# A change to a kernel

A Trainium2 kernel in raw Bass. Each change is traced through the code before it is run; then its result is given, and at the end why.

## The inputs

From the reference program:

~~~python
kernel_name = 'mk_vit_tower_d1_tok_img1024_r4_0c5a11'
~~~

The reference program's inputs, by name, type and shape:

~~~text
x: float32 [16, 3, 96, 96]
L0_tok_weight: float32 [256, 768]
L0_tok_class_token: float32 [1, 1, 256]
L0_tok_pos_embedding: float32 [1, 1, 256]
L0_attn_Wqkv: float32 [256, 768]
L0_attn_Wout: float32 [256, 256]
L0_attn_bout: float32 [256]
L0_ffn_w_q: float32 [256, 512]
L0_ffn_w_k: float32 [256, 512]
L0_ffn_w_gate: float32 [256, 64]
L0_ffn_value_experts: float32 [8, 8, 256, 64]
L0_ffn_output_experts: float32 [8, 8, 64, 256]
~~~

## The kernel

This version passes the check below. Parts that the changes do not touch are left out, as marked.

~~~python
from contextlib import ExitStack
import numpy as np
import concourse.bass as bass
from concourse import mybir
from concourse.alu_op_type import AluOpType as ALU
ACT = mybir.ActivationFunctionType
AX = mybir.AxisListType.X
F32 = mybir.dt.float32
F32R = mybir.dt.float32r
BF16 = mybir.dt.bfloat16
U8 = mybir.dt.uint8
P = 128
# ... lines 13 to 15 left out
S = NPATCH + 1
SE = S + S % 2
D = 256
KC = D // P
DIN = PATCH * PATCH * CH
DC = DIN // P
T = B * S
GI = 3
G = -(-B // GI)
R = GI * S
RL = -(-R // 16) * 16
TP = G * R
NT = -(-T // P)
HALF = T // 2
# ... lines 30 to 33 left out
JP = 4
RT = 2
JS = JP // RT
# ... lines 37 to 39 left out
NH2, DH2, NE = 8, 64, 8
C2 = NH2 // 2
QR = DH2 + S
# ... lines 43 to 55 left out
for _n, _k in (("ident", 128), ("cos", S), ("sin", S), ("par", 4 + JS), ("ahead", S), ("cbias", S),
# ... lines 57 to 60 left out
def shape_constants():
# ... lines 62 to 65 left out
    put("ident", np.eye(P, dtype=np.float32))
# ... lines 67 to 71 left out
    scale2 = DH2 ** -0.5
    put("par", np.stack([(r // DH1) % 2 == 0, (r // DH1) % 2 == 1, (r < DH2) * scale2, (r >= DH2) * scale2]
                    + [r // 32 % JS == j for j in range(JS)], 1))
    k2 = np.arange(S)
    key = r % DH2
    put("ahead", np.where(key[:, None] > k2[None, :], -BIG, 0.0).astype(np.float32))
    put("cbias", np.where((k2[None, :] > (r % DH2)[:, None]) & (r % DH2 < S)[:, None], -BIG, 0.0).astype(np.float32))
    put("blk2", ((key < S)[:, None] & ((r // DH2)[:, None] == np.arange(32)[None, :] // DH1)).astype(np.float32))
    put("blk", np.concatenate([(t * P + r)[:, None] // S == t * P // S + np.arange(TI_MAX)[None, :]
                               for t in range(NT)], 1).astype(np.float32))
    put("rank", np.tile(np.arange(NE, 0, -1, dtype=np.float32), (P, 1)))
    rows = np.zeros((3, 2 * R), np.float32)
    rows[0, :R] = 1.0
    rows[1, :R] = np.arange(R) % S == 0
    rows[2, R:] = 1.0
    put("rowsel", rows)
    put("hsel", (np.arange(NH2 * NE)[:, None] // NE == np.arange(NH2)[None, :]).astype(np.float32))
    return c
def bcast(ap, axis, n):
    v = ap.unsqueeze(axis)
    shape = list(v.shape)
    shape[axis] = n
    return v.to_broadcast(shape)
def vit_block(nc, x, tokw, vecs, consts, wqkv, wout, w2, ve, oe, mask_rows, out):
    with ExitStack() as ctx:
        def sem(name):
            return ctx.enter_context(nc.semaphore(name))
        def sbuf(stack, name, shape, dt=F32, side="left"):
            return stack.enter_context(nc.sbuf_tensor(name, shape, dt, side=side))
        cst = sbuf(ctx, "cst", [P, NCONST])
        ident_bf = sbuf(ctx, "ident_bf", [P, P], BF16)
        gate_sel = sbuf(ctx, "gate_sel", [NH2 * NE, NH2, DH2], F32R)
        ones = sbuf(ctx, "ones", [P, P])
        half_neg = sbuf(ctx, "half_neg", [P, GI])
        h = sbuf(ctx, "h", [R, G, D])
        W2C = 2 * NH2 * DH2 + NH2 * NE
        w2s = ExitStack()
        w2hi = sbuf(w2s, "w2hi", [P, KC, W2C], F32R, "right")
        w2lo = sbuf(w2s, "w2lo", [P, KC, W2C], F32R, "right")
        NVR = 2
        veraw = sbuf(ctx, "veraw", [P, NVR, KC, NH2 * DH2])
        vehi = sbuf(ctx, "vehi", [P, NVR, KC, NH2 * DH2], F32R)
        velo = sbuf(ctx, "velo", [P, NVR, KC, NH2 * DH2], F32R)
        stat6 = sbuf(ctx, "stat6", [R, 2, 6])
        mv = sbuf(ctx, "mv", [R, 2, G, 2])
        lnv = sbuf(ctx, "lnv", [R, 2, G])
        rstd = sbuf(ctx, "rstd", [R, 2, G])
        xhat = sbuf(ctx, "xhat", [R, 2, D])
        first = ExitStack()
        proj = ExitStack()
        wqhi = sbuf(proj, "wqhi", [P, NW, KC, D], F32R, "right")
        wqlo = sbuf(proj, "wqlo", [P, NW, KC, D], F32R, "right")
        x1hi = sbuf(proj, "x1hi", [P, KC, B, DH2], F32R, "right")
        x1lo = sbuf(proj, "x1lo", [P, KC, B, DH2], F32R, "right")
        wo = sbuf(first, "wo", [P, KC, D])
        biasb = sbuf(first, "biasb", [R, 2, D])
        kun = sbuf(first, "kun", [P, KC, B, QR])
        krot = sbuf(first, "krot", [P, KC, B, QR])
        w2raw = sbuf(first, "w2raw", [P, KC, W2C])
        vblk = sbuf(first, "vblk", [QR, B, PAIRS, 2, DH1])
        tok = ExitStack()
        xp = sbuf(tok, "xp", [RL, G, DIN])
        sqjunk = sbuf(tok, "sqjunk", [R, 2, DIN])
        NQB = 3
        qb = sbuf(tok, "qb", [R, NQB, DIN], BF16)
        NQT = 4
        qT = sbuf(tok, "qT", [P, NQT, DC, R + 1], BF16)
        tw = sbuf(tok, "tw", [P, DC * D])
        tern = sbuf(tok, "tern", [P, DC * D], BF16)
        vrow = sbuf(tok, "vrow", [3, D])
        wqraw = sbuf(tok, "wqraw", [P, NW, KC, D])
        small = sbuf(tok, "small", [P, 8])
        amax = sbuf(tok, "amax", [R, G])
        ssq = sbuf(tok, "ssq", [R, G])
        msq = sbuf(tok, "msq", [R, G])
        rrms = sbuf(tok, "rrms", [R, G])
        amc = sbuf(tok, "amc", [R, G])
        iam = sbuf(tok, "iam", [R, G])
        qsc = sbuf(tok, "qsc", [R, G])
        dqs = sbuf(tok, "dqs", [R, G])
        tok.close()
        ropet = sbuf(first, "ropet", [P, 2, 2, QH])
        ropex = sbuf(first, "ropex", [P, 2, QH])
        keys_bf = sbuf(first, "keys_bf", [P, 2, DH2], BF16)
        ahead_bf = sbuf(first, "ahead_bf", [P, 2 * KC * JS, S], BF16)
        partner = sbuf(first, "partner", [P, 2, QH])
        qun = sbuf(first, "qun", [P, KC, B, JS, S])
        qrot = sbuf(first, "qrot", [P, KC, B, JS, S])
        rden = sbuf(proj, "rden", [P, UN * S], F32, "right")
        yT = sbuf(proj, "yT", [P, KC, TP], F32, "right")
        ed = sbuf(proj, "ed", [QR, RT, KC, BI, JS, S], F32, "right")
        en = sbuf(proj, "en", [QR, 2, 2, RT, KC, 2, JS, S], F32, "right")
        proj.close()
        first.close()
        last = ctx
        v2 = sbuf(last, "v2", [P, NT, NH2, DH2])
        x2hi = sbuf(ctx, "x2hi", [P, KC, TP], F32R)
        x2lo = sbuf(ctx, "x2lo", [P, KC, TP], F32R)
        h1T = sbuf(last, "h1T", [P, KC, TP])
        ez = sbuf(last, "ez", [P, NT, NH2 * NE])
        gate = sbuf(last, "gate", [P, NT, NH2, NE])
        gtop = sbuf(last, "gtop", [P, NT, NH2])
        geq = sbuf(last, "geq", [P, 2, NH2, NE])
        grk = sbuf(last, "grk", [P, 2, NH2])
        onehot = sbuf(last, "onehot", [P, NT, NH2, NE], U8)
        gm = sbuf(last, "gm", [P, NT, NH2, NE])
        gmThi = sbuf(last, "gmThi", [NH2 * NE, T], F32R)
        gmTlo = sbuf(last, "gmTlo", [NH2 * NE, T], F32R)
# ... lines 180 to 208 left out
        ps = ctx.enter_context(nc.psum_tensor("ps", [P, 8, 512], F32))
        x_in = [sem(f"x_in{g}") for g in range(G)]
        tokw_in, ident_in, const_in, vec_in, wqkv_in, w2_in, wout_in = (
            sem(n) for n in ("tokw_in", "ident_in", "const_in", "vec_in", "wqkv_in", "w2_in", "wout_in"))
# ... lines 213 to 217 left out
        names = """pool_setup ident_ready bias_ps bias_sb wabs tot_ps wscale clip_t tern_pre tern_ready sq_done msq_ready rrms_ready
            qpar dqs_ready amaxed yround_ready qb_ready qT_ps proj_ps h0_ready lnv_ready rstd_ready xhat_ready x1T_ps x1hi_ready
            x1lo_ready apart_zero keys_zero vblk_zero wqhi_ready wqlo_ready w2hi_ready w2lo_ready act_read rope_t proj1_ps qT2_sb
            s_ps exp_ready ahead_ready pv_ps den_ps rden_ready yT_ready yT_pad op_ps h0b_ready h1_ready x2T_ps x2hi_ready
# ... lines 222 to 224 left out
        sm = {n: sem(n) for n in names}
        def cols(name, rows=P):
            a, b = _C[name]
            return cst[0:rows, a:b]
# ... lines 229 to 238 left out
        PJ = qk_set(0, 0) + qk_set(0, 1) + [("v", m, 0, 0) for m in range(NV // 2)] + qk_set(1, 0)
# ... lines 240 to 255 left out
        QKT = [slice(0, FRONT), slice(FRONT, T)]
# ... lines 257 to 259 left out
        OP_AFTER = [2, 2, 3, 3, NB, NB]
        DENB = [5, 7, 5, 5]
        D_ORDER = [("pv", NB - 1), ("den", NB - 1), ("out", 2), ("out", 3), ("turn", 0), ("turn", 1), ("out", 4),
                   ("qk", 0), ("qk", 1), ("out", 5), ("qk", 2), ("qk", 3), ("turn", 2), ("qk", 4), ("qk", 5),
                   ("turn", 3), ("qk", 6), ("qk", 7), ("gate", 0), ("turn", 4), ("gate", 1), ("turn", 5),
                   ("gate", 2), ("gate", 3), ("qk", 8), ("qk", 9), ("gate", 4)]
        D_ORDER += [("qk", n) for n in range(10, 2 * NQ2)]
        GATES = [range(t, min(t + 2, NT)) for t in range(0, NT, 2)]
        LAST = (NE - 1) * NT
        JOBS = [(e, t, 0, NH2) for e in range(NE - 1) for t in range(NT)]
        JOBS += [(NE - 1, t, k, k + NH2 // 2) for k in (0, NH2 // 2) for t in range(NT)]
        NJ = len(JOBS)
        JBANK = [4 + n % 4 for n in range(NJ)]
        JPREV = [max([m for m in range(n) if JBANK[m] == JBANK[n]], default=-1) for n in range(NJ)]
        OE_EARLY = [NT * (NVR + 1) + 3, NT * (NVR + 2) + 3, LAST - 1]
        SOFT = [NT - 1 + NT * g for g in range(G)]
        LAG_MAX, LAG_SUM, LAG_TURN = 1, 4, 8
        TILE_G = [TI[t][-1] // GI for t in range(NT)]
        def soft_at(n, lag):
            return [g for g in range(G) if SOFT[g] + lag == n]
        def turn_at(n):
# ... lines 281 to 287 stand in the diff
        block = ctx.enter_context(nc.Block())
        @block.sync
        def _(sp):
            def x_load(g):
                sp.dma_start(xp[:, g, :], x[g]).then_inc(x_in[g], 16)
            x_load(0)
            sp.dma_start(cst[:, 0:P], consts[:, 0:P]).then_inc(ident_in, 16)
            x_load(1)
            sp.dma_start(tw[:], tokw).then_inc(tokw_in, 16)
            x_load(2)
            x_load(3)
            sp.dma_start(cst[:, P:], consts[:, P:]).then_inc(const_in, 16)
            sp.dma_start(vrow[:], vecs).then_inc(vec_in, 16)
            x_load(4)
            x_load(5)
            sp.dma_start(wqraw[:], wqkv).then_inc(wqkv_in, 16)
            sp.dma_start(w2raw[:], w2).then_inc(w2_in, 16)
            sp.dma_start(wo[:], wout).then_inc(wout_in, 16)
            for e in range(NVR):
                sp.dma_start(veraw[:, e], ve[e]).then_inc(ve_in[e], 16)
            def ve_load(e):
# ... lines 309 to 317 left out
            def mask_load(w):
# ... lines 319 to 321 left out
                for p_ in range(2):
                    r0 = (2 * c + p_) * NE + e
                    sp.dma_start(maskb[p_ * DH2:(p_ + 1) * DH2, w % NMR],
                                 bcast(mask_rows[r0:r0 + MEU], 0, DH2)).then_inc(mask_in[w % NMR], 16)
# ... lines 326 to 352 left out
        def _(pool):
            pool.memset(half_neg[:], -0.5).then_inc(sm["pool_setup"], 1)
            pool.memset(vblk[:].rearrange("p i h a b -> p (i h a b)"), 0.0).then_inc(sm["vblk_zero"], 1)
            pool.memset(kun[:, :, :, S:DH2], 0.0).then_inc(sm["keys_zero"], 1)
# ... lines 357 to 361 left out
            for g in range(G):
                pool.wait_ge(sm["sq_done"], g + 1)
                s_ = slice(g, g + 1)
                pool.tensor_scalar(msq[:, s_], ssq[:, s_], 1.0 / DIN, 1e-6, ALU.mult, ALU.add).then_inc(sm["msq_ready"], 1)
                pool.wait_ge(sm["msq_ready"], g + 1)
                pool.tensor_tensor(rrms[:, s_], msq[:, s_], half_neg[0:R, 0:1], ALU.pow).then_inc(sm["rrms_ready"], 1)
                if g == 0:
                    pool.memset(krot[:, :, :, S:DH2], 0.0).then_inc(sm["keys_zero"], 1)
                    pool.memset(ones[:], 1.0).then_inc(sm["pool_setup"], 1)
                elif g == 1:
                    for apart in (x1hi, x1lo):
                        pool.memset(apart[:, :, :, S:].bitcast(F32), 0.0).then_inc(sm["apart_zero"], 1)
            pool.wait_ge(const_in, 16)
            pool.tensor_copy(gate_sel[:], bcast(cols("hsel", NH2 * NE), 2, DH2)).then_inc(sm["pool_setup"], 1)
            def w2_lo(n):
                pool.wait_ge(sm["w2hi_ready"], n + 1)
                part = slice(n % 2 * W2C // 2, (n % 2 + 1) * W2C // 2)
                pool.tensor_tensor(w2lo[:, n // 2, part], w2raw[:, n // 2, part], w2hi[:, n // 2, part].bitcast(F32),
                                   ALU.subtract).then_inc(sm["w2lo_ready"], 1)
            def rstd_of(which, g):
                pool.wait_ge(sm["lnv_ready"], which * G + g + 1)
                pool.tensor_tensor(rstd[:, which, g:g + 1], lnv[:, which, g:g + 1], half_neg[0:R, 0:1],
                                   ALU.pow).then_inc(sm["rstd_ready"], 1)
            rstd_of(0, 0)
            rstd_of(0, 1)
            for g in range(G - 1):
                if g < NW:
                    pool.wait_ge(sm["xhat_ready"], g + 1)
# ... lines 390 to 401 stand in the diff
                pool.wait_ge(sm["vehi_ready"], e + 1)
                pool.tensor_tensor(velo[:, e % NVR], veraw[:, e % NVR], vehi[:, e % NVR].bitcast(F32),
                                   ALU.subtract).then_inc(sm["velo_ready"], 1)
            for g in range(EARLY):
                rstd_of(1, g)
            pool.wait_ge(sm["xhat_ready"], G + EARLY)
            ve_lo(0)
            for g in range(EARLY, G):
                rstd_of(1, g)
            pool.wait_ge(sm["x2lo_ready"], G)
            ve_lo(1)
            def less_max(g):
                k, n = g % 2, C2 * images(g)
                pool.wait_ge(sm["sc_ready"], g + 1)
                pool.tensor_tensor(sc[:, k, 0:n], sc[:, k, 0:n], bcast(mx2[:, k, 0:n], 2, S),
                                   ALU.subtract).then_inc(sm["sub_ready"], 1)
            def probabilities(g):
                k, ni = g % 2, images(g)
                n = C2 * ni
                pool.wait_ge(sm["rs_ready"], g + 1)
                pool.tensor_tensor(prob[:, :, g * R:g * R + ni * S].rearrange("p c (i s) -> p c i s", s=S),
                                   pe2[:, k, 0:n].rearrange("p (c i) s -> p c i s", c=C2),
                                   bcast(rs2[:, k, 0:n].rearrange("p (c i) -> p c i", c=C2), 3, S),
                                   ALU.mult).then_inc(sm["p2_ready"], 1)
# ... lines 426 to 429 left out
            for n in range(NJ):
# ... lines 431 to 438 left out
                if n >= LAST:
                    e, t, h0, h1 = JOBS[n]
                    m, hs = TROWS[t], slice(h0, h1)
                    pool.wait_ge(sm["sel_ready"], n - NT + 1)
                    pool.tensor_tensor(v2[0:m, t, hs], v2[0:m, t, hs], bcast(gtop[0:m, t, hs], 2, DH2),
                                       ALU.mult).then_inc(sm["v2_ready"], 1)
        @block.scalar
        def _(act):
            def square(g):
# ... lines 448 to 450 left out
                act.activation(sqjunk[:, g % 2], xp[0:R, g], ACT.Square,
                               accum_out=ssq[:, g:g + 1]).then_inc(sm["sq_done"], 1)
            def round_up(g):
                act.wait_ge(sm["qpar"], g + 1)
                act.activation(xp[0:R, g], xp[0:R, g], ACT.Copy, bias=ROUND,
                               scale=qsc[:, g:g + 1]).then_inc(sm["yround_ready"], 1)
            def quantised_T(g):
                act.wait_ge(sm["qT_ps"], g + 1)
                if g >= NQT:
                    act.wait_ge(sm["proj_ps"], g - NQT + 1)
                src = ps[:, g % 2, :].bitcast(BF16)[:, 0:DC * (R + 1)].rearrange("p (c t) -> p c t", c=DC)
                act.activation(qT[:, g % NQT, :, 0:R], src[:, :, 0:R], ACT.Copy).then_inc(sm["qT2_sb"], 1)
# ... lines 463 to 471 left out
            def w2_hi(n):
                part = slice(n % 2 * W2C // 2, (n % 2 + 1) * W2C // 2)
                act.wait_ge(w2_in, 16)
                act.activation(w2hi[:, n // 2, part], w2raw[:, n // 2, part], ACT.Copy).then_inc(sm["w2hi_ready"], 1)
            def proj_read(n):
                what, a, c, kind = PJ[n]
                act.wait_ge(sm["proj1_ps"], n + 1)
                if what == "qk":
                    if n == 0:
                        act.wait_ge(sm["qb_ready"], G)
                    im = slice(a * B // 2, (a + 1) * B // 2)
                    src = ps[:, PJB[n], 0:QH].rearrange("p (i s) -> p i s", s=SE)[:, :, 0:S]
                    for j in range(2):
                        dst = kun[:, c, im, DH2 * j:DH2 * j + S] if kind else qun[:, c, im, j]
                        ins = act.activation(dst, src, ACT.Copy, scale=cols("par")[:, (0 if kind else 4) + j:][:, 0:1])
                else:
                    if a == 0:
                        act.wait_ge(sm["vblk_zero"], 1)
                    for ii in range(2):
                        src = ps[DH2 * ii:DH2 * ii + S, PJB[n], :].rearrange("p (i a x) -> p i a x", a=2, x=P)
                        for p_ in range(2):
                            dst = vblk[DH2 * p_:DH2 * p_ + S, NVI * a + ii:NVI * (a + 1):2, :, p_]
                            ins = act.activation(dst, src[:, :, p_].rearrange("p i (h d) -> p i h d", d=DH1), ACT.Copy)
                ins.then_inc(sm["act_read"], 1)
            def bias_rows():
                act.wait_ge(sm["bias_ps"], 1)
                act.activation(biasb[:], ps[0:R, 7, :].rearrange("p (a d) -> p a d", a=2),
                               ACT.Copy).then_inc(sm["bias_sb"], 1)
            square(0)
            round_up(0)
# ... lines 502 to 507 stand in the diff
            square(4)
# ... lines 509 to 520 stand in the diff
            wq_hi(1)
            quantised_T(5)
            x1_hi(0)
            wq_hi(2)
            x1_hi(1)
            for g in range(2, G):
                x1_hi(g)
                w2_hi(g - 2)
            def exps(b, kind):
                if kind == 0 and b >= 2:
                    act.wait_ge(sm["pv_ps"], b - 1)
                if kind == 1 and b >= 1:
                    act.wait_ge(sm["den_ps"], b)
                for t in range(2):
                    act.wait_ge(sm["s_ps"], 2 * unit(b, kind) + t + 1)
                    src = ps[0:QR, 2 * t:2 * t + 2, 0:KC * 2 * JS * S]
                    if kind == 0:
                        dst = en[:, b % 2, t].rearrange("p r c i j s -> p r (c i j s)")
                    else:
                        src = src.rearrange("p r (c x) -> p r c x", c=KC)
                        dst = ed[:, :, :, 2 * t:2 * t + 2].rearrange("p r c i j s -> p r c (i j s)")
# ... lines 542 to 569 left out
            def qk2_evac(n):
# ... lines 571 to 576 left out
                else:
                    act.activation(q2[:, c, col], src, ACT.Copy, scale=DH2 ** -0.5).then_inc(sm["qk2_ready"], 1)
            for kind, n in D_ORDER:
                if kind == "turn":
                    x2_hi(n)
                elif kind == "gate":
                    exp_gate(n)
                elif kind == "qk":
# ... lines 585 to 599 left out
            def spread_p(t):
# ... lines 601 to 603 left out
                for j in range(len(TI[t])):
                    ins = act.activation(ptb[0:m, t, :, j], src, ACT.Copy,
                                         scale=cols("blk", m)[:, t * TI_MAX + j:t * TI_MAX + j + 1])
# ... lines 607 to 640 left out
        def _(dve):
# ... lines 642 to 646 left out
            def absmax(g):
                dve.wait_ge(x_in[g], 16)
                dve.tensor_reduce(amax[:, g:g + 1], xp[0:R, g], AX, ALU.max,
                                  apply_absolute_value=True).then_inc(sm["amaxed"], 1)
            def quant_scales(groups):
                def each(op):
                    for g in groups:
                        op(slice(g, g + 1)).then_inc(sm["qchain"], 1)
                    count["qchain"] = count.get("qchain", 0) + len(groups)
                    dve.wait_ge(sm["qchain"], count["qchain"])
                dve.wait_ge(sm["rrms_ready"], groups[-1] + 1)
                dve.wait_ge(sm["amaxed"], groups[-1] + 1)
                each(lambda s_: dve.tensor_scalar(amc[:, s_], amax[:, s_], rrms[:, s_], Q_EPS, ALU.mult, ALU.max))
                each(lambda s_: dve.reciprocal(iam[:, s_], amc[:, s_]))
                for g in groups:
                    s_ = slice(g, g + 1)
                    dve.scalar_tensor_tensor(out=qsc[:, s_], in0=rrms[:, s_], scalar=127.0, in1=iam[:, s_],
                                             op0=ALU.mult, op1=ALU.mult).then_inc(sm["qpar"], 1)
            def quantised(g):
                dve.wait_ge(sm["yround_ready"], g + 1)
                if g >= NQB:
                    dve.wait_ge(sm["qT_ps"], g - NQB + 1)
                dve.tensor_scalar(qb[:, g % NQB], xp[0:R, g], ROUND, 127.0, ALU.subtract,
                                  ALU.min).then_inc(sm["qb_ready"], 1)
            def ln_stats(which, g):
                step("lnchain", dve.bn_stats(stat6[:, which], h[:, g]))
                step("lnchain", dve.bn_aggr(mv[:, which, g], stat6[:, which]))
                dve.tensor_scalar(lnv[:, which, g:g + 1], mv[:, which, g, 1:2], 1e-5, None,
                                  ALU.add).then_inc(sm["lnv_ready"], 1)
            def ln_apply(which, g):
                n = which * G + g
                dve.wait_ge(sm["rstd_ready"], n + 1)
                if g >= 2:
                    dve.wait_ge(sm["x2T_ps" if which else "x1T_ps"], g - 1)
                dve.tensor_scalar(xhat[:, g % 2], h[:, g], mv[:, which, g, 0:1], rstd[:, which, g:g + 1],
                                  ALU.subtract, ALU.mult).then_inc(sm["xhat_ready"], 1)
            def embed(g):
                dve.wait_ge(sm["proj_ps"], g + 1)
# ... lines 685 to 690 stand in the diff
                ln_stats(0, g)
            def x1_lo(g):
                dve.wait_ge(sm["x1hi_ready"], g + 1)
                n = images(g)
# ... lines 695 to 727 stand in the diff
            ln_apply(0, 0)
            embed(2)
            ln_apply(0, 1)
            x1_lo(0)
            embed(3)
            ln_apply(0, 2)
            x1_lo(1)
            embed(4)
            ln_apply(0, 3)
            x1_lo(2)
            embed(5)
            ln_apply(0, 4)
            x1_lo(3)
            ln_apply(0, 5)
            x1_lo(4)
            x1_lo(5)
            def rope(r):
                hf, c = r // KC, r % KC
                im = slice(hf * B // 2, (hf + 1) * B // 2)
                def by_image(a):
                    return a.rearrange("p k (i s) -> p k i s", s=SE)[:, :, :, 0:S]
                def many(ins):
                    ins.then_inc(sm["rope_t"], 1)
                    count["rope_t"] = count.get("rope_t", 0) + 1
                cos, sin = (bcast(bcast(cols(t), 1, B // 2), 1, 2) for t in ("cos", "sin"))
                n = PJ.index(("qk", hf, c, 0))
                own = ps[:, PJB[n]:PJB[n] + 2, 0:QH]
                tmp, part = by_image(ropet[:, r % 2]), by_image(ropex[:])
                dve.wait_ge(sm["act_read"], act_reads(n + 1))
                many(dve.stream_shuffle(partner[:], own, [i ^ 1 for i in range(32)]))
                step("rope_t", dve.tensor_tensor(tmp, by_image(own), cos, ALU.mult))
                step("rope_t", dve.tensor_tensor(part, by_image(partner[:]), sin, ALU.mult))
                step("rope_t", dve.tensor_tensor(tmp, tmp, part, ALU.add))
                for j in range(2):
                    many(dve.tensor_scalar(qrot[:, c, im, j], tmp[:, 0], cols("par")[:, 4 + j:5 + j], None, ALU.mult))
# ... lines 763 to 776 stand in the diff
            rope(1)
            rope(2)
            rope(3)
            dve.wait_ge(sm["proj1_ps"], NPJ)
            dve.memset(yT[:, :, T:TP], 0.0).then_inc(sm["yT_pad"], 1)
            def denominators(b):
                if b:
                    dve.wait_ge(sm["yT_ready"], b)
                dve.wait_ge(sm["den_ps"], b + 1)
                dve.reciprocal(rden[:], ps[:, DENB[b], 0:UN * S]).then_inc(sm["rden_ready"], 1)
            def normalise(b):
                dve.wait_ge(sm["rden_ready"], b + 1)
                dve.wait_ge(sm["pv_ps"], b + 1)
                dve.tensor_tensor(yT[:, :, b * BI * S:(b + 1) * BI * S],
                                  ps[:, 4 + 2 * (b % 2), 0:UN * S].rearrange("p (c t) -> p c t", c=KC),
                                  rden[:].rearrange("p (c t) -> p c t", c=KC), ALU.mult).then_inc(sm["yT_ready"], 1)
            denominators(0)
            normalise(0)
            denominators(1)
            normalise(1)
            denominators(2)
            normalise(2)
            def residual(g):
                dve.wait_ge(sm["op_ps"], g // 2 * 2 + 2)
                dve.wait_ge(sm["h0b_ready"], g + 1)
                step("h1_ready", dve.tensor_tensor(
                    h[:, g], h[:, g], ps[0:R, OPB[g][0], OPB[g][1]:OPB[g][1] + D], ALU.add))
                ln_stats(1, g)
            def x2_lo(g):
                dve.wait_ge(sm["x2hi_ready"], g + 1)
                tc = slice(g * R, (g + 1) * R)
# ... lines 808 to 829 left out
            def gates(tiles):
                m, n, w = TROWS[tiles[0]], len(tiles), slice(tiles[0], tiles[-1] + 1)
# ... lines 832 to 835 left out
                top, first = gtop[0:m, w].rearrange("p t h -> p (t h)"), grk[0:m, 0:n].rearrange("p t h -> p (t h)")
                step("gchain", dve.tensor_scalar(z, z, 1.0, None, ALU.add))
                step("gchain", dve.reciprocal(gt.rearrange("p a b -> p (a b)"), z.rearrange("p t x -> p (t x)")))
                step("gchain", dve.tensor_reduce(top, gt, AX, ALU.max))
                step("gchain", dve.tensor_tensor(eq, gt, bcast(top, 2, NE), ALU.is_equal))
                step("gchain", dve.tensor_tensor(eq, eq, bcast(cols("rank", m), 1, n * NH2), ALU.mult))
                step("gchain", dve.tensor_reduce(first, eq, AX, ALU.max))
                step("gchain", dve.tensor_tensor(hot, eq, bcast(first, 2, NE), ALU.is_equal))
                dve.tensor_tensor(heads(gm[0:m, w]), hot, gt, ALU.mult).then_inc(sm["gm_ready"], 1)
            def row_max(g):
# ... lines 846 to 849 left out
                for p_ in range(2):
                    rows = slice(DH2 * p_, DH2 * p_ + S)
                    src = ps[rows, 2 + p_, 0:n * S].rearrange("p (u s) -> p u s", s=S)
                    step("schain", dve.tensor_tensor(sc[rows, k, 0:n], src, bcast(cols("cbias")[rows], 1, n), ALU.add))
                dve.tensor_reduce(mx2[:, k, 0:n], sc[:, k, 0:n], AX, ALU.max).then_inc(sm["sc_ready"], 1)
            def row_sum(g):
# ... lines 856 to 859 left out
                step("schain", dve.tensor_reduce(sm2[:, k, 0:n], pe2[:, k, 0:n], AX, ALU.add))
                dve.reciprocal(rs2[:, k, 0:n], sm2[:, k, 0:n]).then_inc(sm["rs_ready"], 1)
            def gate_halves(t):
                dve.wait_ge(sm["gmThi_ready"], t + 1)
                tc, m = slice(t * P, t * P + TROWS[t]), TROWS[t]
# ... lines 865 to 868 left out
            def select(n):
# ... lines 870 to 876 left out
                dve.copy_predicated(v2[0:m, t, h0:h1], bcast(onehot[0:m, t, h0:h1, e], 2, DH2),
                                    ps[0:m, JBANK[n], 0:(h1 - h0) * DH2].rearrange("p (a b) -> p a b", b=DH2)).then_inc(
                    sm["sel_ready"], 1)
            def first_chunk(hf):
                col = slice(hf * HALF, (hf + 1) * HALF)
# ... lines 882 to 884 left out
                step("oT_hi", dve.tensor_tensor(ot[:, col], ps[:, 2 + hf, 0:HALF], gateb[:, 0, col], ALU.mult))
                step("oT_hi", dve.tensor_copy(oT[:, 0, 0, col], ot[:, col]))
                dve.wait_ge(mask_in[0], 32)
                dve.tensor_tensor(gx[:, 0, 0, hf], maskb[:, 0, 0, col], oT[:, 0, 0, col].bitcast(F32),
                                  ALU.mult).then_inc(sm["g_ready"], 1)
                step("oT_hi", dve.tensor_tensor(oT[:, 0, 1, col], ot[:, col], oT[:, 0, 0, col].bitcast(F32), ALU.subtract))
                dve.tensor_tensor(gx[:, 0, 1, hf], maskb[:, 0, 0, col], oT[:, 0, 1, col].bitcast(F32),
                                  ALU.mult).then_inc(sm["glo_ready" if hf else "g0_ready"], 1)
# ... lines 893 to 913 left out
            for k in range(1, C2 * NE):
                c, w = k // NE, k // MEU
                if k % NE == PV_AT + 3 and c + 1 < C2:
                    o = PVB[c + 1]
                    dve.wait_ge(sm["pv2_ps"], c + 1)
                    dve.tensor_tensor(by_half(ot[:]), ps[:, o:o + 2, 0:HALF], by_half(gateb[:, c + 1]),
                                      ALU.mult).then_inc(sm["ot_ready"], 1)
# ... lines 921 to 932 left out
                dve.tensor_tensor(gx[:, k % NGR].rearrange("p a b t -> p a (b t)"),
                                  bcast(maskb[:, w % NMR, k % MEU], 1, 2), oT[:, c % 2].bitcast(F32),
                                  ALU.mult).then_inc(sm["glo_ready"], 1)
            for m in range(KC):
                for hf in range(2):
                    dve.wait_ge(sm["acc_done"], 2 * m + hf + 1)
                    dve.tensor_tensor(yo[:, m, hf], ps[:, 2 * m + hf, 0:HALF], h1T[:, m, hf * HALF:(hf + 1) * HALF],
                                      ALU.add).then_inc(sm["out_ready"], 1)
        @block.tensor
        def _(pe):
            def bias_job():
                pe.wait_ge(const_in, 16)
                pe.wait_ge(vec_in, 16)
                for a in range(2):
                    ins = pe.matmul(ps[0:R, 7, a * D:(a + 1) * D], cols("rowsel", 3)[:, a * R:(a + 1) * R], vrow[:],
                                    start=True, stop=True)
                ins.then_inc(sm["bias_ps"], 1)
            def total_job():
                pe.wait_ge(sm["pool_setup"], 2)
                pe.wait_ge(sm["wabs"], 1)
                pe.matmul(ps[:, 6, 0:1], ones[:], small[:, 0:1], start=True, stop=True).then_inc(sm["tot_ps"], 1)
# ... lines 954 to 966 left out
            def embed(g):
                qT_there(g)
                if g == 0:
                    pe.wait_ge(sm["tern_ready"], 1)
                if g >= 2:
                    pe.wait_ge(sm["h0_ready"], g - 1)
                for c in range(DC):
                    ins = pe.matmul(ps[0:R, 2 + g % 2, 0:D], qT[:, g % NQT, c, 0:R], tern[:, c * D:(c + 1) * D],
                                    start=(c == 0), stop=(c == DC - 1))
                ins.then_inc(sm["proj_ps"], 1)
            def turn_x(g):
                pe.wait_ge(sm["xhat_ready"], g + 1)
                if g >= 2:
                    pe.wait_ge(sm["x1lo_ready"], g - 1)
# ... lines 981 to 988 left out
            def proj_job(n):
                what, a, c, kind = PJ[n]
                pe.wait_ge(sm["x1lo_ready"], GI if n < NEARLY else G)
                pe.wait_ge(sm["wqlo_ready"], kind + 1 if what == "qk" else NW)
                if PJPREV[n] >= 0:
                    bank_free(PJPREV[n])
                elif PJB[n] >= 6:
                    pe.wait_ge(sm["bias_sb"], 1)
                elif PJB[n] >= 4:
                    pe.wait_ge(sm["x1lo_ready"], G)
                elif PJB[n] >= 2:
                    pe.wait_ge(sm["h0_ready"], G)
                else:
                    qT_there(G - 1)
                if what == "qk":
                    for k in range(KC):
                        wb, im, col = kind, slice(a * B // 2, (a + 1) * B // 2), slice(c * P, (c + 1) * P)
                        ins = split3(pe, ps[:, PJB[n], 0:QH].rearrange("p (i s) -> p i s", s=SE),
                                     wqhi[:, wb, k, col], wqlo[:, wb, k, col],
                                     x1hi[:, k, im, 0:SE], x1lo[:, k, im, 0:SE], k == 0, k == KC - 1)
                else:
                    pe.wait_ge(sm["apart_zero"], 2)
                    for ii in range(NVI // 2):
                        i = NVI * a + 2 * ii
                        for k in range(KC):
                            xh, xl = (x[:, k, i:i + 2].rearrange("p i s -> p (i s)")[:, 0:QR] for x in (x1hi, x1lo))
# ... lines 1015 to 1020 stand in the diff
                elif what == "total":
# ... lines 1022 to 1027 stand in the diff
                    turn_x(n)
                else:
                    proj_job(n)
            for n in range(NSTART, NPJ - 2):
                proj_job(n)
            def scores(b, kind):
                late = b * BI * 2 // B + 1
                u = unit(b, kind)
                if kind:
                    pe.wait_ge(sm["keys_zero"], 1)
                    pe.wait_ge(sm["act_read"], act_reads(PJ.index(("qk", late - 1, KC - 1, 1))))
                else:
                    pe.wait_ge(sm["keys_zero"], 2)
                    pe.wait_ge(sm["ahead_ready"], 2 + RT)
                    pe.wait_ge(sm["rope_t"], RSTEPS * KC * late)
                if u == 0:
                    bank_free(NEARLY - 1)
                for t in range(2):
                    if u:
                        pe.wait_ge(sm["exp_ready"], 2 * u + t - 1)
                    if kind == 0:
                        for r in range(RT):
                            rows = slice(r * P // RT, r * P // RT + S)
                            pe.matmul(ps[0:QR, 2 * t + r, 0:2 * KC * JS * S],
                                      keys_bf[rows].rearrange("p a k -> p (a k)")[:, 0:QR],
                                      ahead_bf[rows].rearrange("p u s -> p (u s)"), start=True, stop=False)
                    for ii in range(2):
                        i = b * BI + 2 * t + ii
                        for c in range(KC):
                            o = (c * 2 + ii) * JS * S
                            for r in range(RT):
                                rows = slice(r * P // RT, (r + 1) * P // RT)
                                key = (kun if kind else krot)[rows, c, i]
                                qry = (qun if kind else qrot)[rows, c, i].rearrange("p a b -> p (a b)")
                                ins = pe.matmul(ps[0:QR, 2 * t + r, o:o + JS * S], key, qry, start=kind == 1,
                                                stop=kind == 1 or (ii, c) == (1, KC - 1))
                    ins.then_inc(sm["s_ps"], 1)
            def attend(b):
# ... lines 1066 to 1069 left out
                for ii in range(BI):
                    if ii % 2 == 0:
                        pe.wait_ge(sm["exp_ready"], 2 * unit(b, 0) + ii // 2 + 1)
                    for c in range(KC):
                        u = c * BI + ii
                        for j in range(JP):
                            vv = vblk[:, b * BI + ii, c * JP + j].rearrange("p a b -> p (a b)")
                            ins = pe.matmul(ps[32 * j:32 * j + 32, 4 + 2 * (b % 2), u * S:(u + 1) * S], vv,
                                            en[:, b % 2, ii // 2, j // JS, c, ii % 2, j % JS], start=True, stop=True)
                ins.then_inc(sm["pv_ps"], 1)
            def denominators(b):
# ... lines 1081 to 1087 left out
                for j in range(JP):
                    ins = pe.matmul(ps[32 * j:32 * j + 32, DENB[b], 0:UN * S], cols("blk2", QR),
                                    ed[:, j // JS, :, :, j % JS], start=True, stop=True)
                ins.then_inc(sm["den_ps"], 1)
            def out_proj(g):
                if g == 0:
                    pe.wait_ge(wout_in, 16)
                elif g == G - 1:
# ... lines 1096 to 1133 left out
            NQ = NH2 * DH2
            def gate_job(t):
# ... lines 1136 to 1140 left out
                tc = slice(t * P, t * P + TROWS[t])
# ... lines 1142 to 1145 left out
            def qk2_job(n):
# ... lines 1147 to 1150 left out
                elif QKB[n] == 7:
                    pe.wait_ge(sm["h1_ready"], EARLY)
                elif QKB[n] < 2:
                    pe.wait_ge(sm["exp_ready"], 4 * NB)
                elif QKB[n] == 4:
                    pe.wait_ge(sm["h1_ready"], 2 * EARLY)
                elif QKB[n] == 5:
# ... lines 1158 to 1168 left out
            for kind, n in D_ORDER:
                if kind == "turn":
                    turn_x2(n)
                elif kind == "gate":
                    gate_job(n)
                elif kind == "out":
                    out_proj(n)
                elif kind == "pv":
                    attend(n)
                elif kind == "den":
# ... lines 1179 to 1181 left out
            def value_job(n):
# ... lines 1183 to 1186 left out
                elif before < NT:
# ... lines 1188 to 1192 left out
                tc, f = slice(t * P, t * P + TROWS[t]), slice(h0 * DH2, h1 * DH2)
                for k in range(KC):
                    ins = split3(pe, ps[0:TROWS[t], JBANK[n], 0:(h1 - h0) * DH2], x2hi[:, k, tc], x2lo[:, k, tc],
# ... lines 1196 to 1206 left out
            def gate_rows(n):
# ... lines 1208 to 1213 left out
                rows, col = gate_sel[:, 2 * c:2 * c + 2].rearrange("p a b -> p (a b)"), slice(hf * HALF, (hf + 1) * HALF)
                pe.matmul(ps[:, hf, 0:HALF], rows, gmTlo[:, col], start=True, stop=False)
                pe.matmul(ps[:, hf, 0:HALF], rows, gmThi[:, col], start=False, stop=True).then_inc(sm["gateb_ps"], 1)
            def scores2(g):
# ... lines 1218 to 1223 left out
                for c in range(C2):
                    for ii in range(ni):
                        i = g * GI + ii
                        tc = slice(i * S, (i + 1) * S)
                        u = c * ni + ii
                        for p_ in range(2):
                            rows = slice(DH2 * p_, DH2 * (p_ + 1))
                            ins = pe.matmul(ps[DH2 * p_:DH2 * p_ + S, 2 + p_, u * S:(u + 1) * S], q2[rows, c, tc], k2[rows, c, tc],
# ... lines 1232 to 1244 left out
            def attend2(c, t, o):
# ... lines 1246 to 1252 left out
                for (hf, more, open_), im in runs:
                    for p_ in range(2):
                        j, q0 = im[0] - TI[t][0], im[0] % (B // 2) * S
                        ins = pe.matmul(ps[DH2 * p_:DH2 * p_ + DH2, o + hf, q0:q0 + len(im) * S],
# ... lines 1257 to 1270 left out
            def product(k, m, hf):
                u = k // OEU
                col = slice(m * P, (m + 1) * P)
                return split3(pe, ps[:, 2 * m + hf, 0:HALF], oehi[u % NOR][:, k % OEU, col], oelo[u % NOR][:, k % OEU, col],
                              gx[:, k % NGR, 0, hf], gx[:, k % NGR, 1, hf], k == 0, k == C2 * NE - 1)
            def first_product(hf):
                def operands(m):
                    return ps[:, 2 * m + hf, 0:HALF], slice(m * P, (m + 1) * P)
# ... lines 1279 to 1328 left out
def kernel(**inputs):
# ... lines 1330 to 1333 left out
    rows = np.zeros((G * GI, S, DIN), np.float32)
    rows[:B, 1:] = patches
    rows = np.concatenate([rows.reshape(G, R, DIN), np.zeros((G, RL - R, DIN), np.float32)], 1)
# ... lines 1337 to 1348 left out
    ve = ve.reshape(NE, KC, P, NH2 * DH2).transpose(0, 2, 1, 3)
    oe = np.asarray(inputs["L0_ffn_output_experts"]).reshape(NE, C2, 2 * DH2, D).transpose(1, 0, 2, 3)
    oe = oe.reshape(C2, NE // OEU, OEU, P, D).transpose(0, 1, 3, 2, 4).reshape(NOU, P, OEU, D)
    arrays = {"x_rows": rows, "tok_weight": tokw, "vectors": vecs, "constants": shape_constants(),
# ... lines 1353 to 1362 left out
~~~

## The check

Each version is built for the chip and then run in the instruction-level simulator with its race detector on. The run must end, and the outputs must be finite and agree with the reference within bounds. A version can fail by a data race, a semaphore race, a deadlock, NaN or inf, wrong values, a read of memory that it has not written, or a refusal by the build. The simulator fills memory that was never written with NaN and refuses most reads of bytes that still belong to an earlier tile.

## Change 1, to the kernel above

~~~diff
--- before.py
+++ after.py
@@ -281,7 +281,7 @@
             return [t for t in range(NT) if SOFT[TILE_G[t]] + LAG_TURN == n]
         def groups_of(t):
             return -(-min((t + 1) * P, T) // R)
-        START = [("turn", 0), ("turn", 1), ("total", 0), ("bias", 0), ("turn", 2), ("embed", 0), ("turn", 3), ("embed", 1),
+        START = [("turn", 0), ("turn", 1), ("total", 0), ("bias", 0), ("warm", 8), ("embed", 0), ("turn", 2), ("turn", 3), ("embed", 1),
                  ("turn", 4), ("embed", 2), ("turn", 5), ("x", 0), ("embed", 3), ("x", 1), ("embed", 4), ("x", 2),
                  ("embed", 5), ("x", 3), ("job", 0), ("x", 4), ("job", 1), ("x", 5), ("job", 2), ("job", 3)]
         NSTART = len([w for w in START if w[0] == "job"])
@@ -390,12 +390,11 @@
                     qkv_lo(g)
                 if g + 2 < G:
                     rstd_of(0, g + 2)
-            pool.wait_ge(sm["x1lo_ready"], G)
-            for g in range(G):
-                pool.tensor_tensor(h[:, g], h[:, g], biasb[:, 1], ALU.add).then_inc(sm["h0b_ready"], 1)
             for n in range(4):
                 pool.wait_ge(sm["rope_t"], RSTEPS * (n + 1))
                 w2_lo(n)
+            for g in range(G):
+                pool.tensor_tensor(h[:, g], h[:, g], biasb[:, 1], ALU.add).then_inc(sm["h0b_ready"], 1)
             def ve_lo(e):
                 if e >= NVR:
                     pool.wait_ge(sm["ve_ps"], NT * (e - NVR + 1))
@@ -502,6 +501,8 @@
             square(1)
             quantised_T(0)
             round_up(1)
+            act.wait_ge(tokw_in, 16)
+            act.activation(tern[:], tw[:], ACT.Abs, accum_out=small[:, 0:1]).then_inc(sm["wabs"], 1)
             square(2)
             square(3)
             quantised_T(1)
@@ -509,12 +510,12 @@
             act.wait_ge(sm["tern_pre"], 1)
             act.activation(tern[:], tw[:], ACT.Copy, bias=-ROUND).then_inc(sm["tern_ready"], 1)
             round_up(2)
+            round_up(3)
             square(5)
             bias_rows()
             quantised_T(2)
-            round_up(3)
+            quantised_T(3)
             round_up(4)
-            quantised_T(3)
             round_up(5)
             wq_hi(0)
             quantised_T(4)
@@ -685,6 +686,8 @@
                 if g == 0:
                     dve.wait_ge(sm["bias_sb"], 1)
                     dve.wait_ge(sm["dqs_ready"], 1)
+                elif g == 4:
+                    dve.wait_ge(sm["dqs_ready"], 2)
                 step("h0_ready", dve.scalar_tensor_tensor(
                     out=h[:, g], in0=ps[0:R, 2 + g % 2, 0:D], scalar=dqs[:, g:g + 1], in1=biasb[:, 0],
                     op0=ALU.mult, op1=ALU.add))
@@ -695,33 +698,41 @@
                 hi, lo = (x[:, :, g * GI:g * GI + n, 0:S] for x in (x1hi, x1lo))
                 dve.tensor_tensor(lo, ps[:, 4 + g % 2, 0:KC * R].rearrange("p (c i s) -> p c i s", c=KC, s=S)[:, :, 0:n],
                                   hi.bitcast(F32), ALU.subtract).then_inc(sm["x1lo_ready"], 1)
+            def ahead():
+                dve.tensor_copy(ahead_bf[:], bcast(cols("ahead"), 1, 2 * KC * JS)).then_inc(sm["ahead_ready"], 1)
+            def ahead_keys():
+                dve.memset(keys_bf[:], 0.0).then_inc(sm["ahead_ready"], 1)
+                dve.wait_ge(sm["ahead_ready"], 1)
+                for r in range(RT):
+                    rows = slice(r * P // RT, r * P // RT + S)
+                    dve.tensor_copy(keys_bf[rows, :, 0:S],
+                                    bcast(cols("ident")[rows, rows], 1, 2)).then_inc(sm["ahead_ready"], 1)
             absmax(0)
             dve.wait_ge(ident_in, 16)
             dve.tensor_copy(ident_bf[:], cols("ident")).then_inc(sm["ident_ready"], 1)
             quant_scales([0])
             absmax(1)
             quantised(0)
+            ahead_keys()
             quant_scales([1])
-            dve.wait_ge(tokw_in, 16)
-            dve.tensor_reduce(small[:, 0:1], tw[:], AX, ALU.add, apply_absolute_value=True).then_inc(sm["wabs"], 1)
             quantised(1)
+            absmax(2)
+            absmax(3)
             dve.wait_ge(sm["tot_ps"], 1)
             step("wscale", dve.tensor_scalar(small[:, 1:2], ps[:, 6, 0:1], 1.0 / (D * DIN), Q_EPS, ALU.mult, ALU.max))
             step("wscale", dve.reciprocal(small[:, 2:3], small[:, 1:2]))
             step("clip_t", dve.tensor_scalar(tw[:], tw[:], small[:, 2:3], 1.0, ALU.mult, ALU.min))
             dve.tensor_scalar(tw[:], tw[:], -1.0, ROUND, ALU.max, ALU.add).then_inc(sm["tern_pre"], 1)
-            absmax(2)
-            quant_scales([2])
-            absmax(3)
-            quant_scales([3])
-            quantised(2)
+            quant_scales([2, 3])
             step("wscale", dve.tensor_scalar(small[:, 3:4], small[:, 1:2], 1.0 / 127.0, None, ALU.mult))
             absmax(4)
+            quantised(2)
+            dve.tensor_scalar(dqs[:, 0:4], amc[:, 0:4], small[0:R, 3:4], None, ALU.mult).then_inc(sm["dqs_ready"], 1)
+            quantised(3)
             absmax(5)
+            embed(0)
             quant_scales([4, 5])
-            dve.tensor_scalar(dqs[:], amc[:], small[0:R, 3:4], None, ALU.mult).then_inc(sm["dqs_ready"], 1)
-            quantised(3)
-            embed(0)
+            dve.tensor_scalar(dqs[:, 4:G], amc[:, 4:G], small[0:R, 3:4], None, ALU.mult).then_inc(sm["dqs_ready"], 1)
             quantised(4)
             embed(1)
             quantised(5)
@@ -763,14 +774,6 @@
                 for j in range(2):
                     many(dve.tensor_scalar(krot[:, c, im, DH2 * j:DH2 * j + S], tmp[:, 1], cols("par")[:, j:j + 1],
                                            None, ALU.mult))
-            def ahead():
-                dve.memset(keys_bf[:], 0.0).then_inc(sm["ahead_ready"], 1)
-                dve.tensor_copy(ahead_bf[:], bcast(cols("ahead"), 1, 2 * KC * JS)).then_inc(sm["ahead_ready"], 1)
-                dve.wait_ge(sm["ahead_ready"], 1)
-                for r in range(RT):
-                    rows = slice(r * P // RT, r * P // RT + S)
-                    dve.tensor_copy(keys_bf[rows, :, 0:S],
-                                    bcast(cols("ident")[rows, rows], 1, 2)).then_inc(sm["ahead_ready"], 1)
             ahead()
             rope(0)
             dve.wait_ge(sm["keys_zero"], 2)
@@ -1015,6 +1018,9 @@
                             ins = split3(pe, ps[0:QR, PJB[n], ii * D:(ii + 1) * D], xh, xl,
                                          wqhi[:, NW - 1, k], wqlo[:, NW - 1, k], k == 0, k == KC - 1)
                 ins.then_inc(sm["proj1_ps"], 1)
+            def keep_clock(n, bank):
+                for _ in range(n):
+                    pe.matmul(ps[:, bank, 0:P], cols("ident"), cols("ident"), start=True, stop=True)
             for what, n in START:
                 if what == "turn":
                     turn_q(n)
@@ -1022,6 +1028,8 @@
                     total_job()
                 elif what == "bias":
                     bias_job()
+                elif what == "warm":
+                    keep_clock(n, 4)
                 elif what == "embed":
                     embed(n)
                 elif what == "x":
~~~

### Trace

1. The hunks, in order.
   - `START`: `("warm", 8)` enters before `embed 0`, and `turn 2` moves behind `embed 0`.
   - Pool: the `h0b_ready` adds on `h` move behind the `w2_lo` loop, and the wait on `x1lo_ready >= G` goes.
   - ACT, first hunk: an Abs activation reads `tw`, writes `tern` and `small[:, 0:1]`, and increments `wabs`.
   - ACT, second hunk: `round_up(3)` and `quantised_T(3)` move.
   - DVE `embed`: for g == 4 it waits on `dqs_ready >= 2`.
   - DVE start: `ahead` is split into `ahead` and `ahead_keys`; the latter runs right after `quantised(0)`. The `wabs` reduce goes, scales are grouped `[2, 3]`, and `dqs` is written in two parts.
   - The old `ahead` definition goes; its call before `rope(0)` stays.
   - PE: `keep_clock` writes `ps[:, 4, 0:P]` from `cols("ident")`.

2. Warm matmuls. Both operands are fp32 SBUF and the output is 128 fp32 columns in bank 4, which is legal. `ident` is loaded under `ident_in`, and PE has no printed direct wait on it. However, `total_job` waits for `wabs` behind `round_up(1)`, which waits for `qpar` 2; DVE reaches that after `dve.wait_ge(ident_in, 16)`. The bytes are therefore landed. The next printed user of bank 4 is the `x` job on PE, read by `x1_lo(0)`. The Trainium skill states that matmuls complete in program order, so the two PE writes are ordered.

3. Abs activation. `accum_out` sums |tw| over the row, replacing the reduce. Can DVE's in-place clip of `tw` overtake this read? DVE waits on `tot_ps`, PE's `total_job` waits on `wabs`, and ACT increments that on the activation. This is ordered. The bf16 junk in `tern` is overwritten by ACT's Copy after `tern_pre`, which also follows `wabs`.

4. Could the reordered queues lock?
   - PE turns 0 and 1 need `quantised(0)` and `quantised(1)`. The latter needs `qpar` 2 and `round_up(1)`, both ahead of the Abs.
   - DVE then takes `absmax(2)`, `absmax(3)` and waits for `tot_ps`, which needs only `wabs`.
   - `quant_scales([2, 3])` needs `rrms_ready` 4; squares 2 and 3 stand before ACT's `tern_pre` wait.
   - `quantised(2)` needs `yround_ready` 3, and `quantised(3)` needs 4 plus `qT_ps >= 1`. ACT issues `round_up(2)` and `round_up(3)` before `bias_rows`.
   - DVE `embed(0)` needs `proj_ps` 1, `bias_sb` and `dqs_ready` 1; all come from earlier work. `round_up(4)` needs `qpar` 5, issued after `embed(0)`, and nothing before it on ACT needs group 4.
   
   No cycle shows in the printed lines.

5. `dqs` halves: `embed(0..3)` read columns 0 to 3 after `dqs_ready >= 1`, and `embed(4)` waits for 2. `embed(5)` follows on the same queue. `amc[:, 0:4]` is complete because `quant_scales` waits on `qchain` after that step. Closed.

6. Pool `h0b` adds. The removed wait protected `h` from `ln_apply` still reading it. The last `w2_lo` now waits for `rope_t >= RSTEPS * 4`. DVE's ropes stand behind `ln_apply(0, 5)` and `x1_lo(5)`, and the latter waits for `x1hi_ready` 6, hence for the last `xhat`. The adds are still late enough. `residual` still waits on `h0b_ready`.

7. `ahead_keys` count. The memset gives 1 and the two copies give 3; the later `ahead()` gives 4. PE waits for `2 + RT` = 4. The wait for 1 inside is met only by the memset. The semaphore arithmetic holds.

8. Where does `keys_bf` live? It is allocated after `tok.close()`, so `ropet`, `ropex`, `keys_bf` and so on reuse the left-side space of the `tok` tiles, whose first is `xp`. The old call ran behind `embed(5)`, when `xp` was dead. The new one runs just after `quantised(0)`. Is the overlapped part of `xp` then dead?

9. The offset. Four `DENB` entries and `BI` = 4 give B = 16, agreeing with G = 6. `D_ORDER` has gates 0 to 4, so NT = 5 and 16·S lies in 513 to 640: S is 33 to 40. `QH` is B/2·SE = 8·SE, at least 272. `ropet` takes 16·QH bytes and `ropex` 8·QH, so `keys_bf` starts at least 6528 bytes after `xp`'s start (7296 for S = 37) and is 256 bytes long.

10. The bound on one `xp` group. `quantised_T` needs DC·(R+1) bf16 in one 2 KiB bank. With R = 3S >= 99, DC is at most 10, so DIN <= 1280 and one group is at most 5120 bytes. `keys_bf` therefore cannot lie in `xp[:, 0]`, the only group whose last read is even issued at that point. DIN is in a left-out line; for DIN = 768 and S = 37, group 2 spans 6144 to 9216 and holds it. For 1024 it is group 1. Both tiles cover partition 0.

11. Ordering at that point. DVE has waited only for `x_in[0]`, `x_in[1]`, `ident_in`, group 0's scales and `yround_ready` 1. If group 2 is hit, `x_load(2)` writes the bytes under `x_in[2]`, first awaited on DVE by `absmax(2)`, after `ahead_keys()`. The memset and that DMA are unordered. If group 1 is hit, ACT's `square(1)` follows `round_up(0)`, so `yround_ready` 1 does not cover its read; `rrms_ready` 2 is awaited only afterwards. Any later group has a like pending DMA. A very small DIN would put the tile past `xp`, in other `tok` scratch, but `DC` chunking makes this unlikely.

12. The values suffer too: zeros and identity ones replace token pixels, or the DMA replaces the keys that `scores` later uses as its mask operand.

13. Weighing. Warm matmuls, Abs, `dqs`, `h0b` and the queue orders hold. The early `keys_bf` writes collide with live `xp` bytes with nothing ordering them, on every schedule. The forecast is a data race, met before any output could be compared.

Verdict before the run: it fails with a data race (chance of passing: 5 in 100).

### Result

The version failed with a data race.

~~~text
RaceCondition: Single-core race (core 0)
WRITE(keys_bf) without proper synchronization with prior op WRITE(xp) that updates x_in2 to 16, but this WRITE only waited on x_in2 >= 0. The prior op is SDMA packets on HWDGE queue of SP (qSPDynamicHW) engines 0,1,2,3,4,5,6,7,8,9,10,11,12,13,14,15 (#4 on engine 0).
Prior Instruction I-56 :  SP DMACopy out=[dt.float32@xp_set+1536:[[4608, 112], [1, 768]]] in=[dt.float32@x_rows_set+172032:[[768, 112], [1, 768]]] queue=qSPDynamicHW mode=Copy oob_is_err=True cce_op=AluOpType.bypass single_packet=False ant_dge_precooked=True  update:S[x_in2]+=16
Current Instruction I-686 : DVE Memset out=[dt.uint32@keys_bf_set:[[64, 128], [1, 64]]] mode=Const constant=0  update:S[ahead_ready]++1
~~~

## Trying a fix

Steps 8 to 11 found it. I-686 is the `keys_bf` memset; I-56, `x_load(2)`, writes `xp` group 2 at element 1536, byte 6144, under `x_in2`. The repair must give `keys_bf` bytes outside `tok`, so the early call can stay where the change put it.

~~~diff
--- before.py
+++ after.py
@@ -130,4 +130,5 @@
         w2raw = sbuf(first, "w2raw", [P, KC, W2C])
         vblk = sbuf(first, "vblk", [QR, B, PAIRS, 2, DH1])
+        keys_bf = sbuf(first, "keys_bf", [P, 2, DH2], BF16)
         tok = ExitStack()
         xp = sbuf(tok, "xp", [RL, G, DIN])
@@ -153,5 +154,4 @@
         ropet = sbuf(first, "ropet", [P, 2, 2, QH])
         ropex = sbuf(first, "ropex", [P, 2, QH])
-        keys_bf = sbuf(first, "keys_bf", [P, 2, DH2], BF16)
         ahead_bf = sbuf(first, "ahead_bf", [P, 2 * KC * JS, S], BF16)
         partner = sbuf(first, "partner", [P, 2, QH])
~~~

Allocated before `tok` opens, `keys_bf` shares no byte with `xp`, and `ident_in` already covers its inputs. The `tok` tiles move up by 256 bytes per partition, which likely fits. After `first.close()` a later tile, likely in left-out lines, covers the new place; work in `D_ORDER` follows all scores on PE, but a preloading DMA might not. The semaphore counts stay unchanged, so a pass is likely. Chance of passing: 83 in 100.

The patched version passed the check.

The run confirms that storage outside `tok` ends the race and that the change's other edits then pass; it was not run on a chip. The patch cures the fault and adds no order. It costs 256 bytes per partition while `tok` is open and gives up no part of the change. That "work in `D_ORDER` follows all scores on PE" rests on calls of `scores` in left-out lines.

## Why change 1 failed

The deciding rule, disjoint storage or an awaited semaphore, comes from the code and the message; the Trainium skill's DMA page states that only the full count means that the data landed. Before the change the memset stood behind `embed(5)`, whose `proj_ps` wait implies that the tokens were consumed. A chip would be exposed to the same race (not run): a DMA landing last destroys the keys.

The trace in hindsight. The trace's forecast was right. Steps 8 to 11 decided it; the message gives no address for `keys_bf` but settles step 11's two cases as the `x_in[2]` one. Two phrases of step 4 are false. `tot_ps` does not need "only `wabs`": `total_job` also waits for `pool_setup` 2, which the Pool's memset of `ones` gives after group 0's `rrms_ready`, so no lock follows. The other is "nothing before it on ACT needs group 4"; `square(4)` stands before `round_up(4)` and reads `xp[0:R, g]`, and what is true is that nothing before it needs group 4's scales. Step 10's phrase "DIN is in a left-out line" is also false: `DIN = PATCH * PATCH * CH` is printed, and it is the values of `PATCH` and `CH` that are not; the message's row step of 768 for the source gives DIN = 768. Steps 2, 4, 9 and 11 also rest on left-out lines (`turn_q`, `turn_x`, the values of `BI` and `QH`, which step 9 infers from their uses, and the start of the DVE block). The patched version keeps the change's other edits and the early call of `ahead_keys()`.

To carry over. When a first write to a buffer moves earlier, find where that buffer was allocated: if it follows the close of another allocation scope, compute which older tile holds its bytes and check that the new place still waits for that tile's last DMA and last use.
